# A change to a kernel

A Trainium2 kernel in raw Bass. Each change is traced through the code before it is run; then its result is given, and at the end why.

## The inputs

From the reference program:

~~~python
kernel_name = 'mk_audio_tower_d2_tok_audfeat512_r4_7dc85b'
~~~

The reference program's inputs, by name, type and shape:

~~~text
x: float32 [8, 64, 750]
L0_tok_weight: float32 [128, 64, 9]
L0_tok_bias: float32 [128]
L0_attn_Wq: float32 [128, 64]
L0_attn_bq: float32 [64]
L0_attn_Wk: float32 [128, 64]
L0_attn_bk: float32 [64]
L0_attn_Wv: float32 [128, 128]
L0_attn_bv: float32 [128]
L0_attn_gamma: float32 [128]
L0_attn_beta: float32 [128]
L0_ffn_Wr: float32 [128, 8]
L0_ffn_W1: float32 [8, 128, 512]
L0_ffn_b1: float32 [8, 512]
L0_ffn_W2: float32 [8, 512, 128]
L0_ffn_b2: float32 [8, 128]
L1_attn_Wq: float32 [128, 128]
L1_attn_bq: float32 [128]
L1_attn_Wk: float32 [128, 128]
L1_attn_bk: float32 [128]
L1_attn_Wv: float32 [128, 128]
L1_attn_bv: float32 [128]
L1_attn_Wo: float32 [128, 128]
L1_attn_bo: float32 [128]
L1_ffn_Wr: float32 [128, 8]
L1_ffn_br: float32 [8]
L1_ffn_W1: float32 [8, 128, 512]
L1_ffn_b1: float32 [8, 512]
L1_ffn_W2: float32 [8, 512, 128]
L1_ffn_b2: float32 [8, 128]
~~~

## The kernel

This version passes the check below. Parts that the changes do not touch are left out, as marked.

~~~python
from contextlib import ExitStack
import concourse.bass as bass
import concourse.mybir as mybir
import numpy as np
F32, BF16, FP16 = mybir.dt.float32, mybir.dt.bfloat16, mybir.dt.float16
I32 = mybir.dt.int32
ALU = mybir.AluOpType
ACT = mybir.ActivationFunctionType
AX = mybir.AxisListType
class Tensors:
    pass
BATCH, C_IN, SEQ = 8, 64, 750
D = 128
TAPS, PAD = 9, 4
TAP_PAIRS = (TAPS + 1) // 2
TILE = 125
TILES = SEQ // TILE
PAIRS = TILES // 2
HALF = SEQ // 2
TOKENS = BATCH * SEQ
ALL_TILES = BATCH * TILES
# ... lines 22 to 30 left out
MAX_TILES = TOKENS // 128 + EXPERTS
# ... lines 32 to 37 left out
F_TILES = HIDDEN // 128
# ... lines 39 to 44 left out
def constants(nc, ctx):
    T = Tensors()
    T.resid = ctx.enter_context(nc.sbuf_tensor("resid", [TILE, ALL_TILES, D], F32))
    T.ident = ctx.enter_context(nc.sbuf_tensor("ident", [128, 128], F32))
    T.ident16 = ctx.enter_context(nc.sbuf_tensor("ident16", [128, 128], BF16))
    T.minus_half = ctx.enter_context(nc.sbuf_tensor("minus_half", [128, 8], F32))
    T.expert_start = ctx.enter_context(nc.sbuf_tensor("expert_start", [128, 1], I32))
    T.partition = ctx.enter_context(nc.sbuf_tensor("partition", [128, 1], I32))
    T.chunk_of = ctx.enter_context(nc.sbuf_tensor("chunk_of", [128, 1], I32))
    T.start_of = ctx.enter_context(nc.sbuf_tensor("start_of", [128, EXPERTS], F32))
    T.steps = ctx.enter_context(nc.sbuf_tensor("steps", [128, HALF + 1], FP16))
    T.slot_row = ctx.enter_context(nc.sbuf_tensor("slot_row", [128, CAPACITY], F32))
    T.slot_col = ctx.enter_context(nc.sbuf_tensor("slot_col", [128, EXPERTS * SLOT_TILES], F32))
    T.blank = ctx.enter_context(nc.sbuf_tensor("blank", [128, ROW1], F32))
    T.zeros = ctx.enter_context(nc.sbuf_tensor("zeros", [128, 128], F32))
    T.center = ctx.enter_context(nc.sbuf_tensor("center", [128, 128], F32))
    T.tile_table = ctx.enter_context(nc.sbuf_tensor("tile_table", [1, 2, MAX_TILES], I32))
    T.again = ctx.enter_context(nc.sbuf_tensor("rows_taken_again", [128, MAX_TILES], F32))
    T.blanks_stored = ctx.enter_context(nc.semaphore("blanks_stored"))
    T.h3_loaded = [ctx.enter_context(nc.semaphore(f"h3_loaded_{n}")) for n in range(3)]
    return T
def load_residual(sp, T, rows, n, semaphore):
    sp.dma_start(T.resid[:, n * TILES:(n + 1) * TILES, :],
                 rows[n * SEQ:(n + 1) * SEQ, :].rearrange("(p i) d -> p i d", i=TILES)).then_inc(semaphore, 16)
def late_weights(nc, ctx, T):
    def sb(name, shape):
        return ctx.enter_context(nc.sbuf_tensor(name, shape, F32))
    T.wq_sb, T.wk_sb, T.wv_sb = sb("d_w_q", [D, D]), sb("d_w_k", [D, D]), sb("d_w_v", [D, D + EXPERTS])
    T.bq_sb, T.bk_sb = sb("d_b_q", [D, 1]), sb("d_b_k", [D, 1])
    T.bv_sb, T.bo_sb = sb("d_b_v", [TILE, D]), sb("d_b_o", [TILE, D])
    T.wo_sb = sb("d_w_o", [D, D + EXPERTS])
    T.wr_sb = sb("d_w_r", [D, EXPERTS])
    T.br_sb = sb("d_b_r", [TILE, EXPERTS])
    T.w1_sb = sb("experts_w1", [D, EXPERTS, ROW_W1])
    T.w2_sb = sb("experts_w2", [128, EXPERTS * F_TILES * D])
    T.b2_sb = sb("e_b2", [128, EXPERTS * D])
    T.weights_loaded = ctx.enter_context(nc.semaphore("late_weights_loaded"))
    T.LOADS = 13
# ... lines 83 to 95 left out
def prepare(nc, T):
    with ExitStack() as ctx:
        filled = ctx.enter_context(nc.semaphore("filled"))
        made = ctx.enter_context(nc.semaphore("identities_made"))
        block = ctx.enter_context(nc.Block())
        @block.gpsimd
        def _(pool):
# ... lines 103 to 106 left out
            for m in (T.ident, T.ident16):
# ... lines 108 to 114 left out
        def _(dve):
            dve.wait_ge(made, 4)
            dve.tensor_scalar(T.center[:], T.ident[:], -1.0 / D, None, ALU.add)
# ... lines 118 to 121 left out
def conv_and_causal_attention(nc, T, x, conv_w, conv_b, wq, bq, wk, bk, wv, bv, gamma, beta, wr,
                              h2_rows, x2_rows, logits_rows, a1, f1, moe_rows):
    with ExitStack() as ctx:
        def sb(name, shape, dt=F32):
            return ctx.enter_context(nc.sbuf_tensor(name, shape, dt))
        def sem(name):
            return ctx.enter_context(nc.semaphore(name))
        CONV_LOADS, LOADS = 3, 9
        xpad = sb("xpad", [128, SEQ + 2 * PAD])
# ... lines 131 to 133 left out
        w_v = sb("w_v", [D, D])
        b_qk = sb("b_qk", [2 * D_ATT, 1])
        b_v = sb("b_v", [TILE, D])
        gam = sb("gam", [TILE, D])
# ... lines 138 to 145 stand in the diff
        v = sb("v", [TILE, 2, TILES, D])
        probs = sb("probs", [TILE, 2, TILES, TILE])
        probsT = sb("probsT", [TILE, TILES, TILE])
        neg_max = sb("neg_max", [TILE, TILES])
        row_sum = sb("row_sum", [TILE, TILES])
        row_inv = sb("row_inv", [TILE, TILES])
        y = sb("y", [TILE, 2 * TILES, D])
        z = sb("z", [TILE, TILES, D])
        hb = sb("hb", [TILE, TILES, D])
        x2 = sb("x2", [TILE, TILES, D])
        x2T = sb("x2T", [D, SEQ])
# ... lines 157 to 160 left out
        rs1 = sb("rs1", [TILE, TILES])
        nm1 = sb("nm1", [TILE, TILES])
        shift1 = sb("shift1", [TILE, TILES])
        st2 = sb("st2", [TILE, TILES, 6])
        mv2 = sb("mv2", [TILE, TILES, 2])
        ve2 = sb("ve2", [TILE, TILES])
        rs2 = sb("rs2", [TILE, TILES])
        st3 = sb("st3", [TILE, TILES, 6])
        mv3 = sb("mv3", [TILE, TILES, 2])
        ve3 = sb("ve3", [TILE, TILES])
        rs3 = sb("rs3", [TILE, TILES])
        ps = ctx.enter_context(nc.psum_tensor("ps", [128, 8, 512], F32))
# ... lines 173 to 179 stand in the diff
        conv_loaded, weights_loaded = sem("conv_loaded"), sem("weights_loaded")
        pads_zero = sem("pads_zero")
        mask_made = sem("mask_made")
        x_loaded = sem("x_loaded")
        make_done, make_read = sem("make_done"), sem("make_read")
        close_done, close_read = sem("close_done"), sem("close_read")
# ... lines 186 to 192 stand in the diff
        probs_ready = sem("probs_ready")
        probsT_done = sem("probsT_done")
        probsT_ready = sem("probsT_ready")
        pv_done = sem("pv_done")
        y_ready = sem("y_ready")
        ve2_done, rs2_done = sem("ve2_done"), sem("rs2_done")
        hb_ready = sem("hb_ready")
        h2_ready = sem("h2_ready")
        ve3_done, rs3_done = sem("ve3_done"), sem("rs3_done")
        x2_ready = sem("x2_ready")
# ... lines 203 to 212 stand in the diff
            sp.dma_start(xpad[0:C_IN, PAD:PAD + SEQ], src).then_inc(x_loaded, 16)
            sp.dma_start(xpad[C_IN:128, PAD - 1:PAD - 1 + SEQ], src).then_inc(x_loaded, 16)
        @block.sync
        def _(sp):
# ... lines 217 to 222 left out
            for dst, src in ((w_qk[:, 0:D_ATT], wq), (w_qk[:, D_ATT:], wk), (w_v[:], wv),
# ... lines 224 to 226 left out
                             (bet[:], beta.partition_broadcast(TILE))):
                sp.dma_start(dst, src).then_inc(weights_loaded, 16)
            sp.wait_ge(mask_made, 1)
            with nc.allow_non_contiguous_dma(reason="8 columns of 128"):
# ... lines 231 to 243 stand in the diff
                                 T.resid[:, bass.ds(tile, TILES), :]).then_inc(h2_stored, 16)
            step(-1, True, False, False)
            step(0, True, True, False)
# ... lines 247 to 253 stand in the diff
            step(BATCH, False, False, True)
            sp.wait_ge(x2_stored, 16 * BATCH)
            sp.wait_ge(h2_stored, 16 * BATCH)
            sp.wait_ge(logits_stored, 16 * BATCH)
        @block.tensor
        def _(pe):
            def make(b, n):
# ... lines 261 to 267 stand in the diff
                    for i in (2 * n, 2 * n + 1):
                        for m in range(TAP_PAIRS):
                            at = TILE * i + 2 * m
                            mm = pe.matmul(bank[0:TILE, D * (i % 2):D * (i % 2) + D], xpad[:, at:at + TILE],
                                           w_conv[:, m, :], start=(m == 0), stop=(m == TAP_PAIRS - 1))
                elif n < 6:
# ... lines 274 to 280 stand in the diff
                mm.then_inc(make_done, 1)
            def close(b, n):
                wait(pe, close_read, CLOSES * b + min(n, 3))
                if n < 3:
                    pe.wait_ge(x2_ready, PAIRS * b + n + 1)
                    for i in (2 * n, 2 * n + 1):
                        mm = pe.transpose(ps_close[:, 128 * (i % 2):128 * (i % 2) + TILE], x2[:, i, :], T.ident[0:TILE, 0:TILE])
                else:
                    h = n - 3
                    mm = pe.matmul((ps_close, ps_make)[h][:, 0:HALF], w_r[:], x2T[:, h * HALF:(h + 1) * HALF], start=True, stop=True)
# ... lines 291 to 305 stand in the diff
                    if lo >= hi:
                        continue
                    pe.matmul(bank[0:TILE, lo:hi, 0:TILE], qT[:, i * TILE:(i + 1) * TILE],
                              kT[:, lo * TILE:hi * TILE], start=True, stop=(hi <= i))
                pe.matmul(bank[0:TILE, i, 0:TILE], T.ident16[0:TILE, 0:TILE], causal[0:TILE, :],
                          start=False, stop=True).then_inc(scores_done, 1)
            def turn_probs(b, i):
                n = TILES * b + i
                if i == 0:
                    pe.wait_ge(v_ready, b + 1)
                pe.wait_ge(probs_ready, n + 1)
                wait(pe, probsT_ready, n)
                for j in range(min(4, i + 1)):
# ... lines 319 to 337 stand in the diff
            def step(b, has_make, has_attend, has_close):
                for i in range(TILES):
                    if has_attend and i < TILES - 1:
# ... lines 341 to 348 stand in the diff
                        make(b + 1, 3)
                    if has_attend:
# ... lines 351 to 363 stand in the diff
                if has_close:
                    close(b - 1, 3)
                    close(b - 1, 4)
            pe.wait_ge(conv_loaded, 16 * CONV_LOADS)
            pe.wait_ge(mask_made, 6)
# ... lines 369 to 375 stand in the diff
        @block.scalar
        def _(act):
            def move_pair(done, count, to, bank, g, read):
                act.wait_ge(done, count)
                act.copy(to[:, 2 * g * TILE:(2 * g + 2) * TILE].rearrange("p (s t) -> p s t", s=2),
                         bank[:, 0:256].rearrange("p (s t) -> p s t", s=2)[:, :, 0:TILE]).then_inc(read, 1)
            def exp(b, i):
                act.wait_ge(max_done, TILES * b + i + 1)
                act.activation(probs[:, i % 2, 0:i + 1, :], ps_scores[i % 2][0:TILE, 0:i + 1, 0:TILE], ACT.Exp,
# ... lines 385 to 393 stand in the diff
            def step(b, has_make, has_attend, has_close):
                for i in range(TILES):
                    if has_make and i == 5:
                        move_pair(make_done, MAKES * (b + 1) + 4, xnT, ps_make, 0, make_read)
                    if has_attend:
                        act.wait_ge(probsT_done, TILES * b + i + 1)
                        m = min(4, i + 1)
                        copy = act.copy(probsT[:, 0:m, :], ps_probsT[:, 0:m, 0:TILE])
                        if i >= 4:
                            copy = act.copy(probsT[:, 4:i + 1, :], ps_probsT_last[:, 0:i - 3, 0:TILE])
                        copy.then_inc(probsT_ready, 1)
# ... lines 405 to 424 stand in the diff
                    wait(act, logits_stored, 16 * (b - 1))
                    for h in range(2):
                        act.wait_ge(close_done, CLOSES * (b - 1) + 4 + h)
                        act.copy(logits[:, h, :], (ps_close, ps_make)[h][0:8, 0:HALF]).then_inc(close_read, 1)
                    act.wait_ge(close_read, CLOSES * b)
                    act.dma_start(logits_rows[:, bass.ds(SEQ * (b - 1), SEQ)],
                                  logits[:].rearrange("e a t -> e (a t)")).then_inc(logits_stored, 16)
            act.wait_ge(weights_loaded, 16 * LOADS)
# ... lines 433 to 439 stand in the diff
        @block.gpsimd
        def _(pool):
            pool.memset(xpad[:], 0.0).then_inc(pads_zero, 1)
            pool.memset(w_r[:], 0.0).then_inc(mask_made, 1)
# ... lines 444 to 454 left out
            def rsqrt(var_done, count, rs, ve, done, nm=None, shift=None):
                pool.wait_ge(var_done, count)
                last = pool.tensor_tensor(rs[:], ve[:], T.minus_half[0:TILE, 0:TILES], ALU.pow)
                if nm is not None:
                    pool.drain()
# ... lines 460 to 484 stand in the diff
        @block.vector
        def _(dve):
            def resid_tile(n):
                return T.resid[:, bass.ds(n, 1), :].rearrange("p a d -> p (a d)")
            def stats(src_of, tiles, st):
                dve.drain()
                for t in tiles:
                    dve.bn_stats(st[:, t, :], src_of(t))
            def collect(st, mv, ve, ve_done, nm=None):
                dve.drain()
                for t in range(TILES):
                    dve.bn_aggr(mv[:, t, :], st[:, t, :])
                dve.drain()
                if nm is not None:
                    dve.tensor_scalar(nm[:], mv[:, :, 0], -1.0, None, ALU.mult)
                dve.tensor_scalar(ve[:], mv[:, :, 1], LN_EPS, None, ALU.add).then_inc(ve_done, 1)
            def take_conv(b, i):
                if 1 <= i <= 3:
                    g = i - 1
                    dve.wait_ge(make_done, MAKES * b + g + 1)
                    dve.tensor_tensor(T.resid[:, bass.ds(TILES * b + 2 * g, 2), :],
                                      (ps_close if g == 1 else ps_make)[0:TILE, 0:2 * D].rearrange("p (s d) -> p s d", d=D),
                                      b_conv[:, :].unsqueeze(1).to_broadcast([TILE, 2, D]), ALU.add).then_inc(make_read, 1)
                    stats(lambda t: resid_tile(TILES * b + t), (2 * g, 2 * g + 1), st1)
            def project(b):
                dve.wait_ge(v_done, b + 1)
                wait(dve, pv_done, TILES * (b - 1))
                dve.tensor_tensor(v[:, bass.ds(b % 2, 1), :, :].rearrange("p a (s i) d -> p (a s) i d", s=2),
                                  ps_v.rearrange("p s (i d) -> p s i d", d=D),
                                  b_v[:, :].unsqueeze(1).unsqueeze(1).to_broadcast([TILE, 2, 3, D]), ALU.add).then_inc(v_ready, 1)
# ... lines 515 to 518 left out
            def y_tile(b, i):
                return y[:, bass.ds(b % 2 * TILES + i, 1), :].rearrange("p a d -> p (a d)")
            def finish(b, i):
                n = TILES * b + i
                dve.wait_ge(probs_ready, n + 1)
                dve.reciprocal(row_inv[:, i:i + 1], row_sum[:, i:i + 1])
                if i == 0:
                    dve.drain()
# ... lines 527 to 541 stand in the diff
                    dve.drain()
                    dve.wait_ge(rs2_done, b + 1)
                    dve.wait_ge(hb_ready, b + 1)
                    for t in range(TILES):
                        dve.scalar_tensor_tensor(resid_tile(TILES * b + t), z[:, t, :], rs2[:, t:t + 1], hb[:, t, :],
                                                 ALU.mult, ALU.add).then_inc(h2_ready, 1)
                if i == 2:
                    stats(lambda t: resid_tile(TILES * b + t), range(TILES), st3)
                if i == 4:
                    collect(st3, mv3, ve3, ve3_done)
                if i == 5:
                    dve.wait_ge(rs3_done, b + 1)
                    wait(dve, x2_stored, 16 * b)
                    wait(dve, close_done, CLOSES * (b - 1) + 3)
                    for t in range(TILES):
                        norm = dve.tensor_scalar(x2[:, t, :], resid_tile(TILES * b + t), mv3[:, t, 0:1], rs3[:, t:t + 1],
                                                 ALU.subtract, ALU.mult)
                        if t % 2:
                            norm.then_inc(x2_ready, 1)
            def step(b, has_make, has_attend, has_close):
                for i in range(TILES):
                    if has_attend and i < TILES - 1:
# ... lines 564 to 577 stand in the diff
                    project(b + 1)
                    negmax(b + 1, 0)
            dve.wait_ge(conv_loaded, 16 * CONV_LOADS)
# ... lines 581 to 587 stand in the diff
def select_tokens(nc, T, logits_rows, x2_rows):
    with ExitStack() as ctx:
        def sb(name, shape, dt=F32):
            return ctx.enter_context(nc.sbuf_tensor(name, shape, dt))
        def sem(name):
            return ctx.enter_context(nc.semaphore(name))
# ... lines 594 to 604 left out
        before = sb("chunks_before", [128, EXPERTS, CHUNKS])
# ... lines 606 to 629 left out
        ps = ctx.enter_context(nc.psum_tensor("p_ps", [128, 8, 512], F32))
# ... lines 631 to 650 left out
        def _(pool):
# ... lines 652 to 667 left out
            pool.affine_select(out=step_back[:], in_=T.ident[:], compare_op=ALU.not_equal, fill=-1.0, base=1,
# ... lines 669 to 675 left out
        def _(pe):
            pe.wait_ge(d, 1)
            pe.transpose(ps[0:1, 0, 0:128], own_max[:], T.ident[:]).then_inc(pe_s, 1)
# ... lines 679 to 685 left out
            for k in range(3):
                mm = pe.transpose(ps[0:TILE, 3, 128 * k:128 * k + 128], p[:, k * TILE:(k + 1) * TILE], T.ident[:])
            mm.then_inc(pe_s, 1)
            with pe.Fori(0, SEARCHES // TURN) as it:
# ... lines 690 to 707 left out
        def _(dve):
# ... lines 709 to 713 left out
            dve.tensor_copy(max_spread[:], max_row[:, :].unsqueeze(2).to_broadcast([1, EXPERTS, CHUNKS])).then_inc(d, 1)
# ... lines 715 to 729 left out
            with dve.Fori(0, SEARCHES // TURN) as it:
                for j in range(TURN):
# ... lines 732 to 744 left out
                    dve.scalar_tensor_tensor(trials[:], steps[:], digit_bits[:, 0:1], found[:, :].to_broadcast([128, 3]),
# ... lines 746 to 775 left out
def experts_by_token_choice(nc, T, x2_rows, h2_rows, w1, b1, w2, b2):
    GROUP = 4
    GROUPS = EXPERTS * CAPACITY // (GROUP * 128)
    RING = 4
    LOOK_AHEAD = 3
    PER_EXPERT = GROUPS // EXPERTS
    with ExitStack() as ctx:
        def sb(name, shape, dt=F32):
            return ctx.enter_context(nc.sbuf_tensor(name, shape, dt))
        def sem(name):
            return ctx.enter_context(nc.semaphore(name))
# ... lines 787 to 800 left out
        ps = ctx.enter_context(nc.psum_tensor("c_ps", [128, 8, 512], F32))
# ... lines 802 to 814 left out
        def wait(eng, semaphore, value):
            if not isinstance(value, int) or value > 0:
                eng.wait_ge(semaphore, value)
# ... lines 818 to 830 left out
        def _(pool):
            def gather(G):
                r = G % RING
                wait(pool, y_scaled, G - RING + 1)
                for i in range(GROUP):
                    pool.wait_ge(ids_ready, GROUP * G + i + 1)
                    pool.indirect_dma_start(
                        out=xs[:, r, i, :], out_offset=None, in_=x2_rows[:, :],
                        in_offset=bass.IndirectOffsetOnAxis(ap=ids[:, r, i:i + 1], axis=0)).then_inc(gathered[r], 16)
            def scatter(G):
# ... lines 841 to 844 left out
                for i in range(GROUP):
                    pool.indirect_dma_start(
                        out=h2_rows[:, :], out_offset=bass.IndirectOffsetOnAxis(ap=ids_out[:, G % RING, i:i + 1], axis=0),
# ... lines 848 to 857 left out
        def _(pe):
# ... lines 859 to 867 left out
            def turn_x(G):
                pe.wait_ge(gathered[G % RING], 64 * (G // RING + 1))
                wait(pe, xT_ready, G)
                for i in range(GROUP):
                    mm = pe.transpose(ps_x[:, 128 * i:128 * i + 128], xs[:, G % RING, i, 0:D], T.ident[:])
                mm.then_inc(xT_done, 1)
# ... lines 874 to 881 left out
            def output(G):
                pe.wait_ge(h_ready, F_TILES * (G + 1))
                wait(pe, y_read, G - 1)
                for i in range(GROUP):
                    for f in range(F_TILES):
                        mm = pe.matmul(ps_y[:, G % 2, 128 * i:128 * i + 128], hT[:, G % 2, f, 128 * i:128 * i + 128],
                                       w2_sb[G // PER_EXPERT % 2][:, f, :], start=(f == 0), stop=(f == F_TILES - 1))
                mm.then_inc(y_done, 1)
# ... lines 890 to 917 left out
        def _(dve):
# ... lines 919 to 934 left out
            def scale(G):
# ... lines 936 to 938 left out
                dve.tensor_tensor(ysum[:], ps_y[:, G % 2, :].rearrange("p (i d) -> p i d", d=D),
                                  b2_sb[e % 2][:, :].unsqueeze(1).to_broadcast([128, GROUP, D]), ALU.add).then_inc(y_read, 1)
# ... lines 941 to 943 left out
                dve.tensor_tensor(ys[:, r], ysum[:], xs[:, r, :, D + e:D + e + 1].to_broadcast([128, GROUP, D]),
# ... lines 945 to 952 left out
def sigmoid_attention(nc, ctx, T, ps, h3_rows, split_q, split_k, moe_rows):
    def sb(name, shape, dt=F32):
        return ctx.enter_context(nc.sbuf_tensor(name, shape, dt))
    def sem(name):
        return ctx.enter_context(nc.semaphore(name))
    STEPS = 2 * STEPS_OF_GROUP
    GROUP_HEADS = HEADS // 2
# ... lines 960 to 962 left out
    MAKES = ("T0", "T1", "Q0", "Q1", "K0", "K1")
# ... lines 964 to 970 left out
    WIDE = D + EXPERTS
    H = PAIRS
    xn = sb("d_xn", [TILE, TILES, D])
    xnT = sb("d_xnT", [D, SEQ])
    rest = sb("d_rest", [D, 2, SEQ])
    parts = sb("d_parts", [D, 2, PARTS, SEQ], BF16)
    qs = sb("d_qs", [HEAD_D * SLOTS, HEADS, SEQ], BF16)
    ks = sb("d_ks", [HEAD_D * SLOTS, HEADS, SEQ], BF16)
# ... lines 979 to 981 left out
    ao = sb("d_ao", [128, SEQ])
    hb = sb("d_hb", [TILE, TILES, D])
# ... lines 984 to 990 left out
    st1, st2 = sb("d_st1", [TILE, TILES, 6]), sb("d_st2", [TILE, TILES, 6])
    mv1, mv2 = sb("d_mv1", [TILE, TILES, 2]), sb("d_mv2", [TILE, TILES, 2])
    ve1, ve2 = sb("d_ve1", [TILE, TILES]), sb("d_ve2", [TILE, TILES])
    rs1, rs2 = sb("d_rs1", [TILE, TILES]), sb("d_rs2", [TILE, TILES])
    logits = sb("d_logits", [TILE, H, EXPERTS])
    best = sb("d_best", [TILE, H])
    first = sb("d_first", [TILE, H, EXPERTS])
# ... lines 998 to 1005 left out
    earlier = sb("d_earlier", [TILE, TILE], BF16)
# ... lines 1007 to 1011 left out
    spare, back, passed, before = table("spare"), table("back"), table("passed"), table("before")
# ... lines 1013 to 1021 left out
    ve1_done, rs1_done = sem("d_ve1_done"), sem("d_rs1_done")
    ve2_done, rs2_done = sem("d_ve2_done"), sem("d_rs2_done")
    xn_ready = sem("d_xn_ready")
# ... lines 1025 to 1030 left out
    v_ready = sem("d_v_ready")
    scores_done, weights_ready = sem("d_scores_done"), sem("d_weights_ready")
    av_done, ao_ready = sem("d_av_done"), sem("d_ao_ready")
    hb_ready, h4_ready = sem("d_hb_ready"), sem("d_h4_ready")
# ... lines 1035 to 1039 left out
    S = Tensors()
    def wait(eng, semaphore, value):
        if not isinstance(value, int) or value > 0:
            eng.wait_ge(semaphore, value)
    def shown(b):
        return b + 1 < BATCH, b + 2 < BATCH, b >= 1
    def side_products():
        numbers = {}
        names = [(0, name) for name in FIRST]
        for b in range(BATCH - 1):
            names += [(b + 1, name) for name in MAKES]
# ... lines 1051 to 1069 left out
    def load_stack(eng, b, which, g):
# ... lines 1071 to 1073 left out
        to, stored, firsts = ((qs, split_q, (0, 0, 0)), (ks, split_k, (0, 1, 2)))[which]
        stored_rows = stored.rearrange("s (r h) t -> (s r) h t", h=HEADS)
        R = HEAD_D
        for at, n, first_part in zip((0, 3, 5), (3, 2, 1), firsts):
            eng.dma_start(to[R * at:R * (at + n), heads, :], stored_rows[R * first_part:R * (first_part + n), heads, :])\
# ... lines 1079 to 1094 left out
    def tensor(pe):
        def by_blocks(out, lhsT, rhs, columns, **flags):
            for c in range(0, columns, 32):
                end = min(c + 32, columns)
                mm = pe.matmul(out[c:end], lhsT[:, c:end], rhs, tile_position=(0, c), **flags)
            return mm
# ... lines 1101 to 1103 left out
        def turn(b, n):
            bank = begin(b, f"T{n}")
            pe.wait_ge(xn_ready, 2 * b + n + 1)
            for i in range(H):
                mm = pe.transpose(bank[:, 128 * i:128 * i + TILE], xn[:, H * n + i, :], T.ident[0:TILE, 0:TILE])
            mm.then_inc(side_done, 1)
        def project(b, name, lo, hi):
            bank = begin(b, name)
            w, h = {"Q": T.wq_sb, "K": T.wk_sb}[name[0]], int(name[1])
            mm = by_blocks(bank[:, lo:hi], w[:], xnT[:, h * HALF + lo:h * HALF + hi], D, start=True, stop=True)
            if hi == HALF:
                mm.then_inc(side_done, 1)
        def value_tile(b, n, i):
            bank = begin(b, f"V{n}")
            at = TILE * (H * n + i)
            mm = by_blocks(bank[0:TILE, WIDE * i:WIDE * i + WIDE], xnT[:, at:at + TILE], T.wv_sb[:], TILE,
                           start=True, stop=True)
            if i == H - 1:
                mm.then_inc(side_done, 1)
        def output_tile(b, half, i):
            bank = begin(b, f"W{half}")
            pe.wait_ge(ao_ready, 2 * b + half + 1)
            at = HALF * half + TILE * i
            mm = by_blocks(bank[0:TILE, WIDE * i:WIDE * i + WIDE], ao[:, at:at + TILE], T.wo_sb[:], TILE,
                           start=True, stop=True)
            if i == H - 1:
                mm.then_inc(side_done, 1)
        def counts(b, half):
            bank = begin(b, f"C{half}")
            pe.wait_ge(chosen_ready, 2 * b + half + 1)
            which = chosen[:].rearrange("p i e -> p (i e)")
            pe.matmul(bank[0:TILE, 0:H * EXPERTS], earlier[:], which, start=True, stop=True)
            pe.matmul(bank[:, 64:64 + H * EXPERTS], ones[:], which, start=True, stop=True).then_inc(side_done, 1)
        def beside(b, s):
            has_make, _, has_close = shown(b)
            for name, piece in (PIECES_AT[s] if has_make else LAST_PIECES_AT.get(s, ())):
# ... lines 1140 to 1146 left out
                if kind == "C" and has_close:
                    counts(b - 1, n)
                if name == "W1" and has_close:
                    output_tile(b - 1, 1, piece)
                if name == "W0" and (s > 0 or has_close):
                    output_tile(b if s > 0 else b - 1, 0, piece)
        def scores(b, s, u):
# ... lines 1154 to 1157 left out
            for j in range(2):
                head = GROUP_HEADS * g + 2 * u + j
                mm = by_blocks(ps_scores[u][:, j, :], ks[:, head, i * TILE:(i + 1) * TILE],
                               qs[:, head, half * HALF:(half + 1) * HALF], TILE, start=True, stop=True)
            mm.then_inc(scores_done, 1)
        def values(b, s, u):
            g, half, i = s // STEPS_OF_GROUP, s % STEPS_OF_GROUP // TILES, s % TILES
            begins = g == 0 and i == 0
            if u == 0:
                if s % STEPS_OF_GROUP == 0:
                    pe.wait_ge(v_ready, 2 * b + g + 1)
                if begins:
                    wait(pe, ao_ready, 2 * b + half - 1)
                pe.wait_ge(weights_ready, 2 * (STEPS * b + s) + 2)
            columns = (slice(0, CUT), slice(CUT, HALF))[u]
            if begins:
                if u == 1:
                    return
                columns = slice(0, HALF)
            for j in range(GROUP_HEADS):
                mm = pe.matmul(ps_ao[half][32 * j:32 * j + 32, columns], v_wide[:, i, GROUP_HEADS * g + j, :],
                               weights[:, s % WEIGHT_RING, j, columns], start=begins,
                               stop=(g == 1 and i == TILES - 1 and u == 1), tile_position=(0, 32 * j))
            if u == 1 or begins:
                mm.then_inc(av_done, 1)
        def step(b):
            for s in range(STEPS):
                for u in range(2):
# ... lines 1186 to 1189 left out
                    if s == 0 and b:
                        values(b - 1, STEPS - 1, u)
                    if s > 0:
                        values(b, s - 1, u)
                beside(b, s)
        pe.wait_ge(T.weights_loaded, 16 * T.LOADS)
        pe.transpose(ps[:, 1, 0:D], T.wo_sb[:, 0:D], T.ident[:]).then_inc(route_done, 1)
        pe.transpose(ps[:, 2, 0:TILE], T.bo_sb[:], T.ident[0:TILE, 0:TILE]).then_inc(route_done, 1)
# ... lines 1198 to 1217 left out
        for u in range(2):
            values(BATCH - 1, STEPS - 1, u)
# ... lines 1220 to 1224 left out
        for n in range(2):
            mm = pe.matmul(ps[0:1, 0, 64 * n:64 * n + MAX_TILES], of_tile[:, n:n + 1], T.ident[0:MAX_TILES, 0:MAX_TILES],
                           start=True, stop=True)
        mm.then_inc(table_turned, 1)
        pe.wait_ge(back_ready, 1)
        pe.matmul(ps[:, 3, 0:MAX_TILES], ones_f[:], back_of[:], start=True, stop=True).then_inc(table_turned, 1)
    def scalar(act):
# ... lines 1232 to 1246 left out
        for n, (to, src) in enumerate(((wo_turned[:], ps[:, 1, 0:D]), (bo_turned[:], ps[:, 2, 0:TILE]),
# ... lines 1248 to 1250 left out
            act.copy(to, src).then_inc(route_read, 1)
# ... lines 1252 to 1262 left out
    def gpsimd(pool):
# ... lines 1264 to 1274 left out
        def add_bias(b, half):
            wait(pool, h4_ready, 2 * (b - 1) + half + 1)
            pool.tensor_tensor(half_of(hb, half), T.resid[:, bass.ds(TILES * b + H * half, H), :],
                               T.bo_sb[:, :].unsqueeze(1).to_broadcast([TILE, H, D]), ALU.add).then_inc(hb_ready, 1)
        def close_rsqrt(b, half):
            pool.wait_ge(ve2_done, 2 * b + half + 1)
            pool.tensor_tensor(half_of(rs2, half), half_of(ve2, half), T.minus_half[0:TILE, 0:H], ALU.pow).then_inc(rs2_done, 1)
            pool.wait_ge(rs2_done, 2 * b + half + 1)
            if (b, half) != (BATCH - 1, 1):
                for t in range(H * half, H * half + H):
                    norm = pool.tensor_scalar(rows[:, t, 0:D], rows[:, t, D:2 * D], mv2[:, t, 0:1], rs2[:, t:t + 1],
                                              ALU.subtract, ALU.mult)
                norm.then_inc(rows_ready, 1)
        def prepare_rsqrt(b):
            pool.wait_ge(ve1_done, b + 1)
            pool.tensor_tensor(rs1[:], ve1[:], T.minus_half[0:TILE, 0:TILES], ALU.pow).then_inc(rs1_done, 1)
            pool.wait_ge(rs1_done, b + 1)
            pool.tensor_tensor(std[:, b % 2, :], ve1[:], rs1[:], ALU.mult).then_inc(std_ready, 1)
        def prepare_norm(b):
            pool.wait_ge(side_done, side[b - 1, "T1"] + 1)
            for t in range(TILES):
                norm = pool.tensor_scalar(xn[:, t, :], T.resid[:, TILES * b + t, :], mv1[:, t, 0:1], rs1[:, t:t + 1],
                                          ALU.subtract, ALU.mult)
                if t % H == H - 1:
                    norm.then_inc(xn_ready, 1)
        def scatter(b, half, tiles=range(H)):
            pool.wait_ge(place_ready, 2 * b + half + 1)
            pool.wait_ge(rows_ready, 2 * b + half + 1)
            for t in tiles:
                i = H * half + t
                pool.indirect_dma_start(
                    out=moe_rows[:, :], out_offset=bass.IndirectOffsetOnAxis(ap=place[:, i:i + 1], axis=0),
                    in_=rows[:, i, :], in_offset=None,
                    bounds_check=EXPERTS * REGION - 1, oob_is_err=False).then_inc(placed[half], 16)
        def step(b):
            has_make, has_prepare, has_close = shown(b)
# ... lines 1311 to 1342 left out
    def vector(dve):
# ... lines 1344 to 1350 left out
        def prepare_stats(b):
            wait(dve, xn_ready, 2 * b)
# ... lines 1353 to 1365 left out
        def take_projected(b, name):
            bank = made(b, name)
# ... lines 1368 to 1373 left out
            dve.scalar_tensor_tensor(rest[:, which, columns], bank[:, 0:HALF], bias, high, ALU.add, ALU.subtract).then_inc(side_read, 1)
# ... lines 1375 to 1384 left out
        def first_norm():
            dve.wait_ge(rs1_done, 1)
            for t in range(TILES):
                norm = dve.tensor_scalar(xn[:, t, :], resid_tile(t), mv1[:, t, 0:1], rs1[:, t:t + 1], ALU.subtract, ALU.mult)
                if t % H == H - 1:
                    norm.then_inc(xn_ready, 1)
# ... lines 1391 to 1406 left out
        def widen_v(b, g):
            dve.drain()
            wait(dve, av_done, STEPS * (b - 1) + STEPS_OF_GROUP * (g + 1))
            dve.tensor_copy(v_wide[:, :, GROUP_HEADS * g:GROUP_HEADS * (g + 1), HEAD_D * g:HEAD_D * (g + 1)],
                            v[:, :, 64 * g:64 * g + 64].rearrange("p i (h d) -> p i h d", d=HEAD_D)).then_inc(v_ready, 1)
# ... lines 1412 to 1431 left out
        def place_rows(b, half):
            bank = made(b, f"C{half}")
# ... lines 1434 to 1465 left out
        def step(b):
            _, has_prepare, has_close = shown(b)
# ... lines 1468 to 1507 left out
        def last_norm(b):
            for t in range(H, TILES):
                norm = dve.tensor_scalar(rows[:, t, 0:D], rows[:, t, D:2 * D], mv2[:, t, 0:1], rs2[:, t:t + 1],
# ... lines 1511 to 1606 left out
    S.rows_placed, S.table_ready = rows_placed, table_ready
    S.sync, S.tensor, S.scalar, S.gpsimd, S.vector = sync, tensor, scalar, gpsimd, vector
    return S
def experts_by_router(nc, ctx, T, ps, attention, moe_rows, w1_sb, w2_sb, b2_sb, out_rows):
    RING = 6
    TURNS = MAX_TILES // RING
    assert TURNS * RING == MAX_TILES
    def sb(name, shape, dt=F32):
        return ctx.enter_context(nc.sbuf_tensor(name, shape, dt))
    def sem(name):
        return ctx.enter_context(nc.semaphore(name))
# ... lines 1618 to 1635 left out
    S = Tensors()
    def wait(eng, semaphore, value):
        if not isinstance(value, int) or value > 0:
            eng.wait_ge(semaphore, value)
# ... lines 1640 to 1671 left out
    def tensor(pe):
# ... lines 1673 to 1677 left out
        def hidden(it, r):
# ... lines 1679 to 1683 left out
            for f in range(F_TILES):
                mm = pe.matmul(ps_h[r % 2][f], w1_now[r % 2][:, 128 * f:128 * f + 128], xT[r % 2][:], start=True, stop=True)
# ... lines 1686 to 1751 left out
        def finish(it, r):
            j = RING * it + r
            dve.wait_ge(base_ready, j + 1)
            dve.wait_ge(y_done, j + 1)
            dve.tensor_tensor(out[r][:], ps_y[r % 2], base[r % 2][:], ALU.add).then_inc(out_ready, 1)
# ... lines 1757 to 1765 left out
    S.sync, S.tensor, S.scalar, S.gpsimd, S.vector = sync, tensor, scalar, gpsimd, vector
    return S
def second_layer(nc, T, h3_rows, split_q, split_k, moe_rows, out_rows):
    with ExitStack() as ctx:
        ps = ctx.enter_context(nc.psum_tensor("d_ps", [128, 8, 512], F32))
# ... lines 1771 to 1803 left out
        T = constants(nc, ctx)
# ... lines 1805 to 1843 left out
~~~

## The check

Each version is built for the chip and then run in the instruction-level simulator with its race detector on. The run must end, and the outputs must be finite and agree with the reference within bounds. A version can fail by a data race, a semaphore race, a deadlock, NaN or inf, wrong values, a read of memory that it has not written, or a refusal by the build. The simulator fills memory that was never written with NaN and refuses most reads of bytes that still belong to an earlier tile.

## Change 1, to the kernel above

~~~diff
--- before.py
+++ after.py
@@ -138,8 +138,7 @@
         bet = sb("bet", [TILE, D])
         w_r = sb("w_r", [D, 128])
         causal = sb("causal", [128, TILE], BF16)
-        xn = sb("xn", [TILE, TILES, D])
-        xn_kept = sb("xn_kept", [TILE, 2, TILES, D])
+        xn = sb("xn", [TILE, 2, TILES, D])
         xnT = sb("xnT", [D, SEQ])
         qT = sb("qT", [128, SEQ])
         kT = sb("kT", [128, SEQ])
@@ -173,7 +172,7 @@
         ps_scores = [ps[:, 2 * n:2 * n + 2, :].rearrange("p a (s d) -> p (a s) d", d=128) for n in range(2)]
         ps_probsT = ps[0:TILE, 4, :].rearrange("p (s d) -> p s d", d=128)
         ps_probsT_last = ps[0:TILE, 7, 0:256].rearrange("p (s d) -> p s d", d=128)
-        ps_out = ps[0:TILE, 5, 0:D]
+        ps_out = [ps[0:TILE, 1 if i == 4 else 5, 0:D] for i in range(TILES)]
         ps_v = ps[0:TILE, 4:6, 0:3 * D]
         ps_make, ps_close = ps[:, 6, :], ps[:, 7, :]
         MAKES, CLOSES = 8, 5
@@ -186,7 +185,6 @@
         ve1_done = sem("ve1_done")
         rs1_done = sem("rs1_done")
         xn_ready = sem("xn_ready")
-        xn_kept_ready = sem("xn_kept_ready")
         v_done, v_ready = sem("v_done"), sem("v_ready")
         scores_done = sem("scores_done")
         max_done = sem("max_done")
@@ -203,10 +201,12 @@
         h2_stored, x2_stored, logits_stored = sem("h2_stored"), sem("x2_stored"), sem("logits_stored")
         block = ctx.enter_context(nc.Block())
         def wait(eng, semaphore, value):
-            if not isinstance(value, int) or value > 0:
+            if value > 0:
                 eng.wait_ge(semaphore, value)
         def make_bank(n):
-            return {1: ps_close, 5: ps[:, 3, :], 7: ps[:, 2, :]}.get(n, ps_make)
+            return {1: ps_close, 4: ps[:, 0, :], 5: ps[:, 3, :], 7: ps[:, 2, :]}.get(n, ps_make)
+        def xn_tile(b, i):
+            return xn[:, bass.ds(b % 2, 1), i, :].rearrange("p a d -> p (a d)")
         def x_rows(b):
             return x[bass.ds(b, 1)].rearrange("a c t -> (a c) t")
         def load_x(sp, src):
@@ -231,13 +231,13 @@
                 sp.dma_start(w_r[:, 0:EXPERTS], wr).then_inc(weights_loaded, 16)
             def step(b, has_make, has_attend, has_close):
                 if has_make:
-                    if not (isinstance(b, int) and b == BATCH - 2):
+                    if b < BATCH - 2:
                         src = x_rows(b + 2)
                         sp.wait_ge(make_done, MAKES * (b + 1) + PAIRS)
                         load_x(sp, src)
                 if has_close:
                     c = b - 1
-                    row, tile = sp.snap(SEQ * c), sp.snap(TILES * c)
+                    row, tile = SEQ * c, TILES * c
                     sp.wait_ge(x2_ready, PAIRS * (c + 1))
                     sp.dma_start(tile_layout(x2_rows[bass.ds(row, SEQ), :]), x2[:]).then_inc(x2_stored, 16)
                     sp.dma_start(tile_layout(h2_rows[bass.ds(row, SEQ), :]),
@@ -247,7 +247,7 @@
             load_late_weights(nc, sp, T, a1, f1)
             store_blanks(sp, T, moe_rows)
             step(1, True, True, True)
-            with sp.Fori(2, BATCH - 2) as b:
+            for b in range(2, BATCH - 2):
                 step(b, True, True, True)
             step(BATCH - 2, True, True, True)
             step(BATCH - 1, False, True, True)
@@ -261,7 +261,7 @@
                 bank = make_bank(n)
                 if n < 2:
                     wait(pe, close_read, CLOSES * (b - 2))
-                wait(pe, make_read, MAKES * b + (0, 0, 1, 3, 4, 4, 6, 6)[n])
+                wait(pe, make_read, MAKES * b + (0, 0, 1, 3, 3, 3, 6, 6)[n])
                 if n < 3:
                     if n == 0:
                         pe.wait_ge(x_loaded, 32 * (b + 1))
@@ -274,7 +274,7 @@
                     g = n - 3
                     pe.wait_ge(xn_ready, PAIRS * b + g + 1)
                     for i in (2 * g, 2 * g + 1):
-                        mm = pe.transpose(bank[:, 128 * (i % 2):128 * (i % 2) + TILE], xn[:, i, :], T.ident[0:TILE, 0:TILE])
+                        mm = pe.transpose(bank[:, 128 * (i % 2):128 * (i % 2) + TILE], xn_tile(b, i), T.ident[0:TILE, 0:TILE])
                 else:
                     h = n - 6
                     mm = pe.matmul(bank[:, 0:HALF], w_qk[:], xnT[:, h * HALF:(h + 1) * HALF], start=True, stop=True)
@@ -291,15 +291,15 @@
                 mm.then_inc(close_done, 1)
             def project_v(b):
                 wait(pe, probsT_ready, TILES * b)
-                wait(pe, y_ready, TILES * b - 1)
+                wait(pe, y_ready, TILES * b)
                 for i in range(TILES):
                     mm = pe.matmul(ps_v[:, i // 3, D * (i % 3):D * (i % 3) + D], xnT[:, i * TILE:(i + 1) * TILE], w_v[:],
                                    start=True, stop=True)
                 mm.then_inc(v_done, 1)
             def scores(b, i):
                 n = TILES * b + i
-                if i == 0:
-                    pe.wait_ge(make_read, MAKES * (b + 1))
+                if i < 2:
+                    pe.wait_ge(make_read, MAKES * b + (MAKES - 1 if i == 0 else MAKES))
                 wait(pe, probs_ready, n - 1)
                 bank = ps_scores[i % 2]
                 for lo, hi in ((0, min(4, i + 1)), (4, i + 1)):
@@ -319,19 +319,18 @@
                     mm = pe.transpose(ps_probsT[:, j, 0:TILE], probs[:, i % 2, j, :], T.ident[0:TILE, 0:TILE])
                 if i == 4:
                     wait(pe, close_read, CLOSES * (b - 1))
-                    if not (isinstance(b, int) and b == BATCH - 1):
+                    if b < BATCH - 1:
                         pe.wait_ge(make_read, MAKES * (b + 1) + PAIRS)
                 for j in range(4, i + 1):
                     mm = pe.transpose(ps_probsT_last[:, j - 4, 0:TILE], probs[:, i % 2, j, :], T.ident[0:TILE, 0:TILE])
                 mm.then_inc(probsT_done, 1)
             def values(b, i):
                 n = TILES * b + i
-                if i == TILES - 1 and not (isinstance(b, int) and b == BATCH - 1):
-                    pe.wait_ge(v_ready, b + 2)
                 pe.wait_ge(probsT_ready, n + 1)
-                wait(pe, y_ready, n)
+                if i != 4:
+                    wait(pe, y_ready, n - (i == 5))
                 for j in range(i + 1):
-                    mm = pe.matmul(ps_out, probsT[:, j, :],
+                    mm = pe.matmul(ps_out[i], probsT[:, j, :],
                                    v[:, bass.ds(b % 2, 1), j, :].rearrange("p a d -> p (a d)"),
                                    start=(j == 0), stop=(j == i))
                 mm.then_inc(pv_done, 1)
@@ -341,8 +340,6 @@
                         scores(b, i + 1)
                     if i > 0 and has_attend:
                         values(b, i - 1)
-                    if i == 0 and has_close:
-                        values(b - 1, TILES - 1)
                     if has_make and i < 3:
                         make(b + 1, i)
                     if has_make and i == 5:
@@ -351,13 +348,16 @@
                         turn_probs(b, i)
                 if not has_attend and has_make:
                     pe.wait_ge(weights_loaded, 16 * LOADS)
-                if has_attend and has_close:
-                    pe.wait_ge(probsT_ready, TILES * (b + 1))
-                for n in (4, 5, 6, 7):
-                    if has_make:
-                        make(b + 1, n)
-                    if has_close and n < 7:
-                        close(b - 1, n - 4)
+                if has_make:
+                    make(b + 1, 4)
+                    make(b + 1, 5)
+                if has_attend:
+                    values(b, TILES - 1)
+                for n in range(3):
+                    if has_close:
+                        close(b - 1, n)
+                    if has_make and n < 2:
+                        make(b + 1, 6 + n)
                 if has_make:
                     project_v(b + 1)
                     scores(b + 1, 0)
@@ -369,7 +369,7 @@
             step(-1, True, False, False)
             step(0, True, True, False)
             step(1, True, True, True)
-            with pe.Fori(2, BATCH - 1) as b:
+            for b in range(2, BATCH - 1):
                 step(b, True, True, True)
             step(BATCH - 1, False, True, True)
             step(BATCH, False, False, True)
@@ -385,9 +385,9 @@
                                bias=neg_max[:, i:i + 1], accum_out=row_sum[:, i:i + 1]).then_inc(probs_ready, 1)
             def norm(b, to, rs, shift, rs_done, ready):
                 act.wait_ge(rs_done, b + 1)
-                first = act.snap(TILES * b)
+                first = TILES * b
                 for t in range(TILES):
-                    step = act.activation(to[:, t, :], T.resid[:, bass.ds(first + t, 1), :].rearrange("p a d -> p (a d)"),
+                    step = act.activation(to(t), T.resid[:, bass.ds(first + t, 1), :].rearrange("p a d -> p (a d)"),
                                           ACT.Identity, bias=shift[:, t:t + 1], scale=rs[:, t:t + 1])
                     if t % 2:
                         step.then_inc(ready, 1)
@@ -405,20 +405,20 @@
                     if has_attend and i < TILES - 1:
                         exp(b, i + 1)
                     if has_make and i == 4:
-                        wait(act, xn_kept_ready, b + 1)
-                        wait(act, make_done, MAKES * b + 6)
-                        norm(b + 1, xn, rs1, shift1, rs1_done, xn_ready)
-                for n in (4, 5, 6, 7):
-                    if has_make and n < 6:
+                        wait(act, y_ready, TILES * b)
+                        norm(b + 1, lambda t: xn_tile(b + 1, t), rs1, shift1, rs1_done, xn_ready)
+                for n in (4, 5):
+                    if has_make:
                         move_pair(make_done, MAKES * (b + 1) + n + 1, xnT, make_bank(n), n - 3, make_read)
-                    if has_make and n >= 6:
+                for n in (6, 7, 8):
+                    if has_close:
+                        move_pair(close_done, CLOSES * (b - 1) + n - 5, x2T, ps_close, n - 6, close_read)
+                    if has_make and n < 8:
                         columns = slice((n - 6) * HALF, (n - 5) * HALF)
                         act.wait_ge(make_done, MAKES * (b + 1) + n + 1)
                         act.activation(qT[0:D_ATT, columns], make_bank(n)[0:D_ATT, 0:HALF], ACT.Identity, bias=b_qk[0:D_ATT, 0:1])
                         act.activation(kT[0:D_ATT, columns], make_bank(n)[D_ATT:, 0:HALF], ACT.Identity, bias=b_qk[D_ATT:, 0:1])\
                             .then_inc(make_read, 1)
-                    if has_close and n < 7:
-                        move_pair(close_done, CLOSES * (b - 1) + n - 3, x2T, ps_close, n - 4, close_read)
                 if has_make:
                     exp(b + 1, 0)
                 if has_close:
@@ -433,7 +433,7 @@
             step(-1, True, False, False)
             step(0, True, True, False)
             step(1, True, True, True)
-            with act.Fori(2, BATCH - 1) as b:
+            for b in range(2, BATCH - 1):
                 step(b, True, True, True)
             step(BATCH - 1, False, True, True)
             step(BATCH, False, False, True)
@@ -460,25 +460,21 @@
                     last = pool.tensor_tensor(shift[:], nm[:], rs[:], ALU.mult)
                 last.then_inc(done, 1)
             def step(b, has_make, has_attend, has_close):
-                if has_close:
-                    c = b - 1
-                    wait(pool, h2_ready, TILES * c)
-                    pool.tensor_tensor(hb[:], T.resid[:, bass.ds(TILES * c, TILES), :],
-                                       bet[:, :].unsqueeze(1).to_broadcast([TILE, TILES, D]), ALU.add).then_inc(hb_ready, 1)
-                    rsqrt(ve2_done, b, rs2, ve2, rs2_done)
                 if has_make:
                     rsqrt(ve1_done, b + 2, rs1, ve1, rs1_done, nm1, shift1)
                 if has_close:
                     rsqrt(ve3_done, b, rs3, ve3, rs3_done)
-                if has_make:
-                    pool.wait_ge(xn_ready, PAIRS * (b + 2))
-                    pool.tensor_copy(xn_kept[:, bass.ds((b + 1) % 2, 1), :, :].rearrange("p a i d -> p (a i) d"), xn[:])\
-                        .then_inc(xn_kept_ready, 1)
+                if has_attend:
+                    wait(pool, x2_ready, PAIRS * b)
+                    wait(pool, h2_ready, TILES * b)
+                    pool.tensor_tensor(hb[:], T.resid[:, bass.ds(TILES * b, TILES), :],
+                                       bet[:, :].unsqueeze(1).to_broadcast([TILE, TILES, D]), ALU.add).then_inc(hb_ready, 1)
+                    rsqrt(ve2_done, b + 1, rs2, ve2, rs2_done)
             step(-1, True, False, False)
             pool.wait_ge(weights_loaded, 16 * LOADS)
             step(0, True, True, False)
             step(1, True, True, True)
-            with pool.Fori(2, BATCH - 1) as b:
+            for b in range(2, BATCH - 1):
                 step(b, True, True, True)
             step(BATCH - 1, False, True, True)
             step(BATCH, False, False, True)
@@ -527,15 +523,12 @@
                 else:
                     stats(lambda t: y_tile(b, t), (i - 1,), st2)
                 if i == 0:
-                    dve.wait_ge(xn_kept_ready, b + 1)
+                    dve.wait_ge(xn_ready, PAIRS * (b + 1))
                 dve.wait_ge(pv_done, n + 1)
-                dve.scalar_tensor_tensor(y_tile(b, i), ps_out, row_inv[:, i:i + 1],
-                                         xn_kept[:, bass.ds(b % 2, 1), i, :].rearrange("p a d -> p (a d)"),
+                dve.scalar_tensor_tensor(y_tile(b, i), ps_out[i], row_inv[:, i:i + 1], xn_tile(b, i),
                                          ALU.mult, ALU.add).then_inc(y_ready, 1)
             def close(b, i):
                 if i == 0:
-                    stats(lambda t: y_tile(b, t), (TILES - 1,), st2)
-                    collect(st2, mv2, ve2, ve2_done)
                     for t in range(TILES):
                         dve.scalar_tensor_tensor(z[:, t, :], y_tile(b, t), mv2[:, t, 0:1], gam[:], ALU.subtract, ALU.mult)
                 if i == 1:
@@ -564,14 +557,16 @@
                         negmax(b, i + 1)
                     if has_attend and i > 0:
                         finish(b, i - 1)
-                    if has_close and i == 0:
-                        finish(b - 1, TILES - 1)
                     if has_make:
                         take_conv(b + 1, i)
                     if has_close:
                         close(b - 1, i)
                     if has_make and i == 3:
                         collect(st1, mv1, ve1, ve1_done, nm1)
+                if has_attend:
+                    finish(b, TILES - 1)
+                    stats(lambda t: y_tile(b, t), (TILES - 1,), st2)
+                    collect(st2, mv2, ve2, ve2_done)
                 if has_make:
                     if not has_attend:
                         dve.wait_ge(weights_loaded, 16 * LOADS)
@@ -581,7 +576,7 @@
             step(-1, True, False, False)
             step(0, True, True, False)
             step(1, True, True, True)
-            with dve.Fori(2, BATCH - 1) as b:
+            for b in range(2, BATCH - 1):
                 step(b, True, True, True)
             step(BATCH - 1, False, True, True)
             step(BATCH, False, False, True)
~~~

### Trace

1. Hunks in order.
- `xn` becomes `[TILE, 2, TILES, D]`; `xn_kept` goes.
- `ps_out` becomes a list: bank 1 for i=4, bank 5 otherwise.
- `xn_kept_ready` is dropped.
- `wait` takes integers only; make 4 moves to bank 0; `xn_tile` is added.
- SP: snaps and Fori become Python integers and a range.
- `make` thresholds for n=4,5 fall from 4 to 3, and its transposes read `xn_tile`.
- `project_v` waits `y_ready` 6b; `scores` waits 8b+7 for i=0 and 8b+8 for i=1.
- `values` drops the `v_ready` wait, skips `y_ready` for i=4 and takes n-1 for i=5.
- PE tail: make 4, make 5, values 5, close 0, make 6, close 1, make 7, close 2.
- ACT: `norm` goes to `xn_tile`; the tail order changes.
- Pool: hb and rs2 work moves to the step that attends; the copy goes.
- DVE: finish 5, its stats and `collect` move to the end of the step. All Foris in these hunks are unrolled.

2. Space: two buffers of 3072 and 6144 bytes become one of 6144, so SBUF shrinks. The unrolled ranges are 2..5 for SP and 2..6 for the others, with explicit steps around them, so every batch occurs once. SP loads x(b+2) for b up to 5, which ends at x(7).

3. Bank 1 for `ps_out[4]`. `ps_scores[0]` is banks 0 and 1, and `scores(b,4)` puts slot 4 in bank 1. Can `values(b,4)` hit it while it is being read? It waits `probsT_ready` 6b+5. ACT's copy needs `turn_probs(b,4)`, which waited `probs_ready` 6b+5, so exp(b,4) has finished, and exp waited on negmax through `max_done`. The old contents are free. The next writer of bank 1 is `scores(b+1,4)`, because `scores(b+1,0)` has hi=1 and `scores(b+1,2)` has hi=3, both in bank 0. Before that, `project_v(b+1)` waited `y_ready` 6b+6, which includes finish(b,4). `start=(j == 0)` opens the group after the scores group stopped. Closed.

4. Bank 5. values(b,0) waits `y_ready` 6b, and `turn_probs(b,0)` earlier waited `v_ready` b+1, so project(b) has read the v banks. For i=1..3 the wait is n. For i=5 the last user is values(b,3), whose reader raises `y_ready` to 6b+4, exactly n-1. `project_v(b+1)` then waits 6b+6, after finish(b,5). The removed `v_ready` b+2 wait served an order in which values 5 followed `project_v(b+1)`; now it precedes it.

5. Bank 0 for make 4, bank 3 for make 5, bank 2 for make 7. At the tail of step b, `turn_probs(b,5)` has waited `probs_ready` 6b+6, so exp 4 and exp 5 are complete and banks 0..3 hold no unread scores. Bank 1 may still be under finish(b,4), but make 4 writes only bank 0. Threshold 8(b+1)+3 says the conv outputs are read; bank 6 with make 3 is not touched by makes 4 or 5. Make 6 returns to bank 6 and waits 8(b+1)+6, which covers makes 3, 4 and 5 and also the whole of `xnT`.

6. Does `scores(b,0)` start too soon at 8b+7? Counts for batch 0: three conv reads give 3, makes 3, 4, 5 give 6, make 6 gives 7, make 7 gives 8. At 7, bank 0 has been read (fifth increment) and the left half of `qT` and `kT`, columns 0..374, is written; tile 0 needs columns 0..124. `scores(b,1)` waits 8 before touching bank 2 (make 7); bank 3 (make 5) is touched later, by `scores(b,5)`. Bank 6 for `close(b-1,4)` needs make 6 read, which is count 7. Closed.

7. Can `make_read`, raised by DVE and ACT, be met by the wrong increments? make(b+1,0) itself waits 8(b+1), so DVE's next increments follow all eight of batch b. make(b+1,3) waits +3 before ACT can raise to +4. No mix.

8. `xn` slots. ACT writes batch b+1 at step b, i=4, after `wait(act, y_ready, TILES * b)`. The same slot held b-1; finish(b-1,5) is the 6b-th `y_ready`. For b=0 the wait is skipped and slot 1 is new. PE's transposes of b-1 were awaited by ACT's own `move_pair`. DVE reads `xn_tile(b, i)` after `xn_ready` 3(b+1). First written before first read.

9. The removed pool wait on `xn_ready` also guarded `rs1` and `shift1`. Is the guard lost? Pool rewrites them at step b after `ve1_done` b+2. DVE raises that at i=3, and at i=1 `finish(b,0)` had waited `xn_ready` 3(b+1), the end of ACT's norm of batch b. The same chain frees `ve1` and `nm1`, since ACT's norm follows `rs1_done`. Closed.

10. Pool's hb. At step b it waits `x2_ready` 3b and `h2_ready` 6b; the latter frees `hb` and `rs2` of b-1. `T.resid` of batch b was written in DVE step b-1; for b=0 both waits vanish, but `rsqrt(ve1_done, 2)` precedes in pool order and follows DVE's step -1. `bet` is loaded, since the weights wait sits between step -1 and step 0. DVE's close(b,1) waits `rs2_done` and `hb_ready` b+1, the values raised here.

11. Cycle test for step b. DVE i=1 needs `rs2_done` b from pool step b-1, fed by `collect` at the end of DVE step b-1. DVE i=3 gives `ve1_done`, pool gives rs1, ACT norms, PE runs makes 4 and 5, then values 5, which DVE's finish 5 awaits. DVE i=5 produces x2 before finish 5, using rs3, which pool does second, before it blocks on `ve2_done` b+1. PE's close 0 needs that x2. `project_v` needs finish 5, already fed. DVE never waits at i=5 on PE work of the same tail: `close_done` 5(b-2)+3 is from the previous step. First trip (b=-1) skips attend and close; step 7 skips makes; step 8 only closes, with `ve3_done` 8 and `close_read` 35. No cycle.

12. ACT tail: makes 4 and 5, then close 0, make 6, close 1, make 7, close 2. `close_done` n-5 is 1, 2, 3, and x2T pieces are 0, 1, 2. PE issues the same order. The removed `probsT_ready` wait before close 0 (bank 7) is replaced by values(b,5), which waits 6b+6. Step 8 has no attend and needs none.

13. `probsT` reuse: ACT overwrites for (b+1,0) after `probsT_done` 6b+7, which PE raises after values(b,5). `probs` slot 0 for exp(b+1,0) is free since ACT has seen `probsT_done` 6b+6.

14. DVE hazards at the moved code. The Trainium skill's VectorE page says the pipeline flush does not make a same-engine read after write safe. `stats` begins with an explicit drain after y tile 5 is written; `collect` drains before bn_aggr and again before ve2. close(b,0) in the next step reads `mv2` and y after those drains. `mv2` is rewritten only after close(b-1,0) used it, and `st2` only after `collect` used it. In finish 5, `row_inv` is followed by the drain in `stats` for tile 4.

15. Forecast: no fault was met. The riskiest new access is `values(b,4)` into bank 1 with no `y_ready` wait; `pe.wait_ge(probsT_ready, n + 1)` closes its start and `wait(pe, y_ready, TILES * b)` in `project_v` closes its end. The version should end with unchanged arithmetic.

Verdict before the run: it passes the check (chance of passing: 88 in 100).

### Result

The version passed the check. It also gave the right result on a Trainium2 chip.

## Why change 1 passed

A near version failed with a data race:

~~~text
PsumBankConflict: PSUM bank conflict (core 0): Activation READ(ps) and the earlier PE WRITE(ps) both use PSUM bank 2, partitions 0-31, and nothing orders them: the earlier instruction is PE instruction #48 and engine Activation is only synchronized with PE instructions through #38.
Prior Instruction I-238 :  PE Matmult out=[dt.float32@ps_set+1152:[[4096, 125], [1, 125]]] in=[dt.bfloat16@causal_set:[[125, 125], [1, 125]], dt.bfloat16@ident16_set:[[128, 125], [1, 125]]] start_tensor_calc=False stop_tensor_calc=True tile_size=(128, 128) tile_position=(0, 0)  update:S[scores_done]++1
[cut]
~~~

From that version to this one:

~~~diff
--- before.py
+++ after.py
@@ -299,5 +299,5 @@
             def scores(b, i):
                 n = TILES * b + i
-                if i in (0, 3):
+                if i < 2:
                     pe.wait_ge(make_read, MAKES * b + (MAKES - 1 if i == 0 else MAKES))
                 wait(pe, probs_ready, n - 1)
~~~

The riskiest spot is the relaxed gate on `scores`. `scores(b, 0)` now waits only for `MAKES * b + MAKES - 1`, so the eighth read, ACT's copy of make 7 out of `ps[:, 2, :]`, may still be running. Tile 0 can bear that: it writes bank 0 and reads columns 0 to 124 of `qT` and `kT`, filled from make 6. `scores(b, 1)` starts in bank 2, where make 7 sits. `if i < 2:` makes it wait for `MAKES * b + MAKES` first. The kernel before the change waited for all eight at i == 0.

The near version had `if i in (0, 3):`, so tiles 1 and 2 went without the full count. Its message names the `causal` matmul at element 1152 of `ps`: 1024 + 128, slot 1 of bank 2, which is tile 1. The Activation read on partitions 0-31 is likely the `qT` activation from `make_bank(7)`, since the message does not print that instruction. The deciding rule comes from the message, and the Trainium skill's PSUM page agrees: two engines on one bank and quadrant need ordering.

Bank 1 for `ps_out[4]` is held at its start by `pe.wait_ge(probsT_ready, n + 1)` and at its end by `wait(pe, y_ready, TILES * b)` in `project_v`.

The trace in hindsight. The forecast was right. Step 6 decided it: it counted the eight reads, gave the left half at 7, and put the wait for 8 before tile 1 touches bank 2, exactly the line that the near version lacked. The trace called bank 1 the riskiest access, while the near run failed in bank 2; both were closed. Step 3 leans on `negmax`, whose body is left out, though the `max_done` wait in `exp` is printed. The passing result settles, for the simulator, the cycle test of step 11 and the slot reuse of step 8; the stated chip run gave the right result too.

To carry over. When a wait for all reads of several PSUM banks is split so that the first user starts early, list which bank each remaining read empties and check that the first later write to that bank is ordered after that read, here by the wait for the full count.
